# A change to a kernel

A Trainium2 kernel in raw Bass. Each change is traced through the code before it is run; then its result is given, and at the end why.

## The inputs

From the reference program:

~~~python
kernel_name = 'mk_gnn_resnorm_d2_gnn_r32_1cd0ec'
~~~

The reference program's inputs, by name, type and shape:

~~~text
x: float32 [3125, 128]
src: int32 [100000]
dst: int32 [100000]
edge_weight: float32 [100000]
L0_gnn_Ws: float32 [2, 128, 128]
L0_gnn_bs: float32 [2, 128]
L0_gnn_Wn: float32 [2, 128, 128]
L0_gnn_bn: float32 [2, 128]
L0_gnn_Wa: float32 [2, 256]
L0_gnn_ba: float32 [2]
L0_gnn_gamma: float32 [2, 128]
L0_gnn_beta: float32 [2, 128]
L1_gnn_kernel: float32 [128, 128]
L1_gnn_bias: float32 [128]
~~~

## The kernel

This version passes the check below. Parts that the changes do not touch are left out, as marked.

~~~python
from contextlib import ExitStack
import concourse.bass as bass
from concourse import mybir
ALU = mybir.AluOpType
ACT = mybir.ActivationFunctionType
AX = mybir.AxisListType
F32 = mybir.dt.float32
F16 = mybir.dt.float16
BF16 = mybir.dt.bfloat16
I32 = mybir.dt.int32
U8 = mybir.dt.uint8
EPS_NORM = 1e-5
EPS_SCORE = 1e-6
ROUND = float(3 << 22)
def gnn_kernel(nc, x, src, dst, edge_weight, Ws, bs, Wn, bn, Wa, ba, gamma, beta, kernel1, bias1, out, all_edges=None):
    N, D = x.shape
    E = src.shape[0]
    L = Ws.shape[0]
    P = 125
    T = N // P
    K = E // P
    assert N == P * T and E == P * K and D == 128
    PASSES = L + 1
    all_edges = E if all_edges is None else all_edges
    PER_BANK = 4
    BANKFULS = -(-T // PER_BANK)
    NW = D + 2
    ONE, B = D, D + 1
    WIN = 2
    GW = 25
    GP = 26
    KEYS = WIN * T
    COLS = -(-N // (WIN * P))
    GROUPS = -(-N // (WIN * GW))
    SLOTS = 128
    HV = 128
    BLOCK = 32
    NBLK = E // BLOCK
    LASTB = (E - SLOTS) // BLOCK
    SPLIT = [(0, 10), (10, 20), (20, 25)]
    CW = COLS * P * WIN
# ... lines 42 to 47 stand in the diff
        def sem(name):
# ... lines 49 to 55 stand in the diff
        edgesT = sb("edgesT", [128, 5, COLS * 5 * GP], BF16)
        hot = sb("hot", [128, 2, HV + KEYS, GP], BF16)
        iota_rep = sb("iota_rep", [128, HV, GP], BF16)
        arena = sb("arena", [128, 20352])
        wideN = sb("wideN", [D, L, NW])
# ... lines 61 to 64 left out
        biasN = sb("biasN", [P, L, NW])
        biasS = sb("biasS", [P, L, D])
        ba_b = sb("ba_b", [P, L])
# ... lines 68 to 74 stand in the diff
        ones16 = sb("ones16", [P, 1], BF16)
        hcur = sb("hcur", [P, 2, 2, D])
        part = sb("part", [128, 1])
# ... lines 78 to 95 stand in the diff
                self.at = 0
            def __call__(self, parts, n):
                self.at += n
                assert self.at <= 20352
                return flat[0:parts, self.at - n:self.at]
        cmp_ = flat[0:P, 0:T * COLS * P // 2 + 1].bitcast(BF16)[:, 0:T * COLS * P].rearrange("p (b w) -> p b w", b=T)
        cut = Carve()
        fetched = cut(P, COLS * 3 * SLOTS).bitcast(I32).rearrange("p (c f e) -> p c f e", c=COLS, f=3)
        e_f = [cut(P, COLS * SLOTS).rearrange("p (c e) -> p c e", c=COLS) for _ in range(4)]
        e_16 = [cut(P, COLS * SLOTS // 2).bitcast(BF16).rearrange("p (c e) -> p c e", c=COLS) for _ in range(5)]
        C = flat[0:P, 0:-(-T * CW // 4)].bitcast(U8)[:, 0:T * CW].rearrange("p (r c) -> p r c", r=T)
        cut = Carve()
        W = [cut(P, T * 2 * P).rearrange("p (r c) -> p r c", r=T) for _ in range(2)]
        WT = [cut(P, T * P).rearrange("p (r q) -> p r q", r=T) for _ in range(2)]
        cut = Carve()
        src_i = cut(P, K).bitcast(I32)
        dst_i = cut(P, K).bitcast(I32)
        wgt = cut(P, K)
        src_hl = cut(P, 2 * K).rearrange("p (j k) -> p j k", j=2)
        dst_tl = cut(P, 2 * K).rearrange("p (j k) -> p j k", j=2)
        onehot = cut(P, T * P).rearrange("p (t q) -> p t q", t=T)
        oh_row = cut(P, P)
        oh_blk = cut(P, T)
        oh_s = cut(P, T)
        msg = cut(P, D)
# ... lines 121 to 137 stand in the diff
        assert NBLK == P * T
        node_table = nc.dram_tensor("node_table", [N, NW], F32).ap()
# ... lines 140 to 142 left out
        blocks = nc.dram_tensor("edge_blocks", [LASTB + 1, 3 * SLOTS], I32).ap()
        x_in_s = sem("x_loaded")
        w_in = sem("weights_loaded")
        samp_in = sem("samples_loaded")
# ... lines 147 to 151 left out
        wide_ok = sem("wide_weights_ready")
        dchain = sem("vector_chain")
# ... lines 154 to 162 stand in the diff
        fetch_in = sem("edges_fetched")
        prep_ok = sem("edge_arrays_ready")
# ... lines 165 to 168 left out
        xt_ps = sem("x_transposed")
# ... lines 170 to 175 left out
        new_x = sem("features_ready")
        A_hot = sem("C_onehots_ready")
        A_bank = sem("C_banks_ready")
        A_ev = sem("C_banks_copied")
# ... lines 180 to 182 left out
        B_ev = [sem(f"sums_copied{l}") for l in range(L)]
# ... lines 184 to 192 left out
        x0_in = sem("input_reloaded")
        x1_out = sem("x1_written")
        x1_in = sem("x1_loaded")
        g_in = sem("general_edges_loaded")
        g_idx = [sem(f"g_indices{l}") for l in range(PASSES)]
        g_go = [sem(f"g_go{l}") for l in range(PASSES)]
        g_rows = [sem(f"g_rows{l}") for l in range(PASSES)]
        g_score = [sem(f"g_score{l}") for l in range(PASSES)]
        g_hot = [sem(f"g_hot{l}") for l in range(PASSES)]
        g_oh = [sem(f"g_onehot{l}") for l in range(PASSES)]
        g_msg = [sem(f"g_messages{l}") for l in range(PASSES)]
        g_used = [sem(f"g_chunks_done{l}") for l in range(PASSES)]
# ... lines 205 to 239 stand in the diff
            body(0, 0, 5, 0)
            body(1, 1, 5, 1)
            with eng.Fori(0, (LAST - 2) // 2) as i:
                body(i * 2 + 2, 0, 5, 2)
                body(i * 2 + 3, 1, 5, 2)
            for s in range(2 + 2 * ((LAST - 2) // 2), LAST):
                body(s, s % 2, 5, 2)
            body(LAST, LAST % 2, LAST_G, 2)
# ... lines 248 to 265 left out
        def products_in(ng, g):
            at, found = -1, []
            for kind, a, b in column_items(ng, 1):
                if kind == "build":
                    at = a
                elif kind == "product" and at == g:
                    found.append(a)
# ... lines 273 to 286 stand in the diff
            if l < L:
                sp.wait_ge(nb_sb, (NBU + BANKFULS) * (l + 1))
                sp.dma_start(node_table.rearrange(hl, t=T), NB).then_inc(tab, 16)
                sp.wait_ge(a_sb, BANKFULS * (l + 1))
                sp.dma_start(a_table.rearrange("(o n) d -> o (n d)", o=1), ab[0:1, 0:N]).then_inc(tab, 16)
            else:
                sp.wait_ge(h_sb, BANKFULS)
                sp.dma_start(h_table.rearrange(tiles, p=P), so[:]).then_inc(tab, 16)
# ... lines 295 to 301 stand in the diff
            fast = is_fast(sp)
            for l in range(PASSES):
# ... lines 304 to 318 stand in the diff
            nc.gpsimd.iota(wins, pattern=[[1, COLS * P]], base=0, channel_multiplier=0, allow_small_or_imprecise_dtypes=True).then_inc(wins_ok, 1)
            nc.gpsimd.iota(small_i[:], pattern=[[1, D]], base=0, channel_multiplier=0).then_inc(iotas, 1)
            nc.gpsimd.iota(part_i[:], pattern=[[0, 1]], base=0, channel_multiplier=1).then_inc(iotas, 1)
            nc.gpsimd.iota(win_i[:], pattern=[[WIN * P, COLS]], base=0, channel_multiplier=WIN).then_inc(iotas, 1)
            nc.gpsimd.memset(edgesT[:].rearrange("q a w -> q (a w)").bitcast(I32), 0).then_inc(reps, 1)
            nc.gpsimd.iota(iota_rep[:], pattern=[[1, HV], [0, GP]], base=0, channel_multiplier=0, allow_small_or_imprecise_dtypes=True).then_inc(reps, 1)
            pool.wait_ge(blocks_out, 48)
            pool.wait_ge(bidx_ok, 1)
# ... lines 327 to 332 stand in the diff
                    pool.wait_ge(tab, 32 * (l + 1) if l < L else 32 * L + 16)
                    with pool.Fori(0, K) as k:
                        pool.wait_ge(g_idx[l], k * 2 + 2)
                        pool.wait_ge(g_msg[l], k + 1)
                        pool.sem_inc(g_go[l], 1)
                        if l < L:
                            pool.indirect_dma_start(rows, None, node_table, bass.IndirectOffsetOnAxis(gidx, 0)).then_inc(g_rows[l], 16)
# ... lines 340 to 353 stand in the diff
                for k in range(JT):
                    last = pe.matmul(ps[0:P, 2 * (j % 2) + k // 3, (k % 3) * (D + 1):(k % 3 + 1) * (D + 1)],
# ... lines 356 to 362 stand in the diff
            pe.sem_inc(C_o, FREE_O)
            def build(G, slot, i):
                w0, w1 = SPLIT[i]
                pe.wait_ge(C_hot, G + 1)
                pe.wait_ge(C_ev, G * 3 + (i + 1))
                for w in range(w0, w1):
                    for j in range(3):
                        last = pe.matmul(ps[:, i, (w - w0) * KEYS:(w - w0 + 1) * KEYS], HI[:, slot, :, w],
                                         KW[:, slot, :, j, w], start=(j == 0), stop=(j == 2))
                last.then_inc(C_bank, 1)
            def turn(par, q, k, evacs, n, bank):
                pe.wait_ge(C_ev, evacs)
                pe.wait_ge(C_tev, n + 1)
                for r in span(q):
                    last = pe.transpose(ps[0:P, bank, (r % PER_BANK) * P:(r % PER_BANK + 1) * P],
                                        W[par][:, r, k * P:(k + 1) * P], ident[0:P, 0:P])
                last.then_inc(C_t, 1)
            def product(sp, par, q, ks, turned):
# ... lines 381 to 385 left out
                for k in range(ks):
                    last = pe.matmul(ps[:, 5 + q % 3, 0:n], hcur[:, par, k, :],
# ... lines 388 to 405 left out
            for q in range(BANKFULS):
                for r in span(q):
                    last = pe.transpose(ps[0:P, q, (r % PER_BANK) * D:(r % PER_BANK + 1) * D], accT[:, r * P:(r + 1) * P], ident[:])
                last.then_inc(C_back, 1)
        def general_products(pe, l):
            def chunk(k, first):
                pe.wait_ge(g_oh[l], k + 1)
                pe.wait_ge(g_msg[l], k + 2)
                for t in range(T):
                    last = pe.matmul(ps[0:P, t // PER_BANK, (t % PER_BANK) * D:(t % PER_BANK + 1) * D], onehot[:, t, :], msg,
                                     start=(first and t % PER_BANK == 0), stop=False, skip_group_check=True)
                if l < L:
                    last = pe.matmul(ps[0:P, 7, 0:T], oh_row, oh_s, start=first, stop=False, skip_group_check=True)
                last.then_inc(g_used[l], 1)
            pe.sem_inc(g_used[l], 1)
            chunk(0, True)
            with pe.Fori(1, K) as k:
# ... lines 423 to 428 stand in the diff
                for c in range(COLS):
                    last = pe.matmul(ps[0:P, 7, c:c + 1], cmp_[:, b, c * P:(c + 1) * P], ones16[:],
                                     start=(b == 0 and c == 0), stop=False, skip_group_check=True)
            last.then_inc(cnt_ok, 1)
# ... lines 433 to 441 stand in the diff
                pe.wait_ge(xt_sv, 4 * (l + 1))
                pe.wait_ge(xt_sa, 3 * (l + 1))
                pe.wait_ge(w_in, LOADS)
                if l == L:
                    for q in range(BANKFULS):
                        for t in span(q):
                            last = pe.matmul(ps[0:P, q, (t % PER_BANK) * D:(t % PER_BANK + 1) * D],
                                             xT[:, t * P:(t + 1) * P], kern[:], start=True, stop=True)
                        last.then_inc(nb_ps, 1)
                    return
                pe.wait_ge(wide_ok, L)
                for u in range(U_ALL):
                    if u >= 7:
                        pe.wait_ge(nb_sb, (NBU + BANKFULS) * l + u - 6)
                    if u < NBU:
                        for r in range(3 * u, min(T, 3 * u + 3)):
                            last = pe.matmul(ps[0:P, u % 7, (r % 3) * NW:(r % 3 + 1) * NW], xT[:, r::T], wideN[:, l, :], start=True, stop=True)
                        last.then_inc(nb_ps, 1)
                    elif u < NBU + BANKFULS:
                        for t in span(u - NBU):
                            last = pe.matmul(ps[0:P, u % 7, (t % PER_BANK) * D:(t % PER_BANK + 1) * D], xT[:, t * P:(t + 1) * P],
# ... lines 463 to 472 left out
            for u in range(10):
# ... lines 474 to 478 left out
                for j, c in enumerate(cs):
                    last = pe.transpose(ps[:, u % 7, :].bitcast(BF16)[:, j * 128:j * 128 + P], e_16[a][:, c, :], ident16[0:P, 0:P])
                last.then_inc(et_ps, 1)
            pe.wait_ge(caught_ok, 1)
            pe.wait_ge(bidx_ok, 1)
# ... lines 484 to 499 stand in the diff
                    nodes(l)
                if l < L:
                    pe.wait_ge(nb_sb, (NBU + BANKFULS) * (l + 1))
                    pe.wait_ge(a_sb, BANKFULS * (l + 1))
                else:
# ... lines 505 to 528 stand in the diff
                act.wait_ge(C_bank, G * 3 + (i + 1 + FREE_C))
                n = (w1 - w0) * WIN
                c0 = g * GC + WIN * w0
                nc.scalar.copy(W[par][:, :, c0:c0 + n], ps[0:P, i, 0:n * T].rearrange("p (c r) -> p r c", r=T)).then_inc(C_ev, 1)
            def turn(sp, q, k, n, bank):
                act.wait_ge(C_t, n + (1 + FREE_T))
                act.wait_ge(C_o, sp * 7 + (q + 1))
                m = len(span(q))
                nc.scalar.copy(WT[k][:, q * PER_BANK:q * PER_BANK + m, :],
                               ps[0:P, bank, 0:m * P].rearrange("p (r c) -> p r c", c=P)).then_inc(C_tev, 1)
# ... lines 539 to 556 left out
        def _(act):
# ... lines 558 to 590 left out
            for u in range(10):
# ... lines 592 to 594 left out
                nc.scalar.copy(edgesT[:, a, c0 * 5 * GP:c1 * 5 * GP].rearrange("q (c g w) -> q c g w", g=5, w=GP)[:, :, :, 0:GW],
                               ps[:, u % 7, :].bitcast(BF16)[:, 0:(c1 - c0) * 128].rearrange("q (c w) -> q c w", w=128)[:, :, 0:P]
# ... lines 597 to 616 stand in the diff
                    with act.If(fast == 0):
# ... lines 618 to 652 stand in the diff
                nc.vector.tensor_tensor(KEY[:, slot], gathered(1, G).to_broadcast([128, KEYS, GP]), iota_rep[:, 0:KEYS, :],
                                        ALU.is_equal).then_inc(C_key, 1)
# ... lines 655 to 661 stand in the diff
                part = accT[:, q * PER_BANK * P:q * PER_BANK * P + n]
                dve.wait_ge(C_o, sp * 7 + (q + 1 + FREE_O))
                dve.wait_ge(C_add, sp * 7 + (q + 1))
                nc.vector.tensor_tensor(part, part, ps[:, 5 + q % 3, 0:n], ALU.add).then_inc(C_add, 1)
            def column(s, par, ng, behind):
                for g in range(ng):
                    build(s * 5 + g, (par + g) % 2)
                    if g and behind:
                        for q in products_in(ng, g - 1):
                            add(s - 1, q)
                    if g == 0 and behind == 2:
                        for q in products_in(5, 4):
                            add(s - 2, q)
            columns_loop(dve, column)
            for q in products_in(LAST_G, LAST_G - 1):
                add(LAST - 1, q)
            for q in range(BANKFULS):
                add(LAST, q)
        def general_sums(dve, l):
            def link(ins):
                ins.then_inc(g_chain, 1)
                g_steps[0] += 1
                dve.wait_ge(g_chain, g_steps[0])
# ... lines 685 to 694 left out
            with dve.Fori(0, K) as k:
# ... lines 696 to 698 left out
                nc.vector.tensor_scalar(oh_row, iota_f[0:P, 0:P], row[:, bass.ds(k, 1)], None, ALU.is_equal).then_inc(g_hot[l], 1)
                nc.vector.tensor_scalar(oh_blk, iota_f[0:P, 0:T], blk[:, bass.ds(k, 1)], None, ALU.is_equal).then_inc(g_hot[l], 1)
                dve.wait_ge(g_hot[l], k * 2 + 2)
                nc.vector.tensor_tensor(onehot, oh_row.unsqueeze(1).to_broadcast([P, T, P]), oh_blk.unsqueeze(2).to_broadcast([P, T, P]),
                                        ALU.mult).then_inc(g_oh[l], 1)
                if l < L:
                    dve.wait_ge(g_score[l], k + 1)
                    nc.vector.tensor_scalar(oh_s, oh_blk, score, None, ALU.mult)
                    nc.vector.tensor_scalar(msg, rows[:, 0:D], score, None, ALU.mult).then_inc(g_msg[l], 1)
                else:
# ... lines 709 to 720 stand in the diff
            def link(ins):
# ... lines 722 to 731 stand in the diff
            nc.vector.memset(ones16[:], 1.0).then_inc(consts, 1)
# ... lines 733 to 738 stand in the diff
            link(nc.vector.tensor_copy(first_t[:], win_i[:]))
            link(nc.vector.tensor_scalar(ident[:], iota_f[:], part[:], None, ALU.is_equal))
            link(nc.vector.tensor_copy(ident16[:], ident[:]))
            dve.sem_inc(consts, 1)
            dve.wait_ge(cnt_ok, 1)
            link(nc.vector.tensor_scalar(bidx_f[:], ps[0:P, 7, 0:COLS], -1.0, 0.0, ALU.add, ALU.max))
# ... lines 745 to 752 stand in the diff
                nc.vector.tensor_scalar(wa1_rep[:, l, :], wa1_rep[:, l, :], wa1[:, l:l + 1], None, ALU.mult).then_inc(wide_ok, 1)
            def nodes(l):
                for q in range(0, BANKFULS, 2):
                    n = len(span(q)) * P
                    dve.wait_ge(xt_ps, l * BANKFULS + q + 1)
                    nc.vector.tensor_copy(xT[:, q * PER_BANK * P:q * PER_BANK * P + n], ps[:, q, 0:n]).then_inc(xt_sv, 1)
# ... lines 759 to 783 left out
            nc.vector.tensor_scalar(f0, f3, WIN * WIN / 4, 0.0, ALU.is_lt, ALU.add, accum_out=caught[:]).then_inc(caught_ok, 1)
# ... lines 785 to 788 left out
            link(nc.vector.tensor_tensor(f1, w, e_16[2], ALU.subtract))
            nc.vector.tensor_copy(e_16[3], f1).then_inc(prep_ok, 1)
            dve.wait_ge(prep_ok, 4)
            link(nc.vector.tensor_tensor(f2, f1, e_16[3], ALU.subtract))
# ... lines 793 to 808 stand in the diff
                    nodes(l)
# ... lines 810 to 861 stand in the diff
    import numpy as _np
# ... lines 863 to 867 left out
    for name in _INS:
        a = _np.ascontiguousarray(inputs[name])
        arrays[f"in_{name}_dram"] = a
        args.append(nc.dram_tensor(f"in_{name}_dram", a.shape, _mybir.dt.from_np(a.dtype), kind="ExternalInput").ap())
# ... lines 872 to 875 left out
~~~

## The check

Each version is built for the chip and then run in the instruction-level simulator with its race detector on. The run must end, and the outputs must be finite and agree with the reference within bounds. A version can fail by a data race, a semaphore race, a deadlock, NaN or inf, wrong values, a read of memory that it has not written, or a refusal by the build. The simulator fills memory that was never written with NaN and refuses most reads of bytes that still belong to an earlier tile. The race detector takes semaphore waits and drains, with what follows from them, as order. Queue order serves between TensorE's matmuls and transposes, except in the row-tile case below; on another engine it does not order a compute instruction's write after an earlier compute instruction's read, whatever the distance. It also counts as data races, when nothing orders them, two engines on one PSUM bank and 32-partition quadrant, reads included; two matmuls from different row tiles of one tiling mode into one bank and quadrant; and two Pool instructions in which different Q7 cores both read or both write the same 16 partitions, the cores being counted from each operand's start partition. A wait on an engine's compute instruction covers its earlier compute instructions. Most reads of SBUF or PSUM bytes last written under another tensor's name are refused, padding included.

## Change 1, to the kernel above

~~~diff
--- before.py
+++ after.py
@@ -42,6 +42,7 @@
     GC = GW * WIN
     JT = 5
     JC = JT * P
+    READY = [-(-(j + 1) * JC // GC) for j in range(T // JT)]
     with ExitStack() as ctx:
         def sb(name, shape, dt=F32):
             return ctx.enter_context(nc.sbuf_tensor(name, shape, dt))
@@ -49,7 +50,7 @@
             return ctx.enter_context(nc.semaphore(name))
         ps = ctx.enter_context(nc.psum_tensor("ps", [128, 8, 512], F32))
         xs = sb("xs", [P, T, D])
-        xa = sb("xa", [128, T * (D + 1)])
+        xa = sb("xa", [128, T * D])
         nb = sb("nb", [128, 4056])
         so = sb("so", [P, T, D])
         ab = sb("ab", [P, T * D])
@@ -68,7 +69,12 @@
         gam = sb("gam", [P, L, D])
         bet = sb("bet", [P, L, D])
         bi1 = sb("bi1", [P, D])
-        st = sb("st", [P, 3, T])
+        den = sb("den", [P, T])
+        stats = sb("stats", [P, JT, 6])
+        mv = sb("mv", [P, 2, JT, 2])
+        veps = sb("veps", [P, 2, JT])
+        rstd = sb("rstd", [P, 2, JT])
+        minus_half = sb("minus_half", [P, JT])
         ident = sb("ident", [128, 128])
         ident16 = sb("ident16", [128, 128], BF16)
         ones = sb("ones", [P, 1])
@@ -78,18 +84,18 @@
         caught = sb("caught", [P, 1])
         fast_i = sb("fast_i", [1, 1], I32)
         xT = xa[:, 0:N]
-        agg = xa[0:P, :].rearrange("p (t d) -> p t d", d=D + 1)
         accum = xa[0:P, 0:T * D].rearrange("p (t d) -> p t d", d=D)
         NB = nb[0:P, 0:T * NW].rearrange("p (t d) -> p t d", d=NW)
         accT = xa[:, 0:N]
-        x_in = nb[0:P, 0:T * D].rearrange("p (t d) -> p t d", d=D)
         KW = nb[:, 0:3 * KEYS * GP].bitcast(BF16).rearrange("q (s k j w) -> q s k j w", s=2, j=3, w=GP)
         tmp = ab[:].rearrange("p (t d) -> p t d", d=D)
         HI = hot[:, :, 0:HV, :]
         KEY = hot[:, :, HV:HV + KEYS, :]
         hotf = hot[:].rearrange("q s v w -> q (s v w)").bitcast(F32)
-        S = [hotf[0:P, j * JC:(j + 1) * JC] for j in range(2)]
-        PR = [hotf[0:P, (2 + j) * JC:(3 + j) * JC] for j in range(2)]
+        x_in = hotf[0:P, 0:T * D].rearrange("p (t d) -> p t d", d=D)
+        score_bufs = sb("score_bufs", [P, 3 * JC])
+        S = [score_bufs[:, j * JC:(j + 1) * JC] for j in range(2)]
+        PR = [score_bufs[:, 2 * JC:3 * JC], nb[0:P, T * NW:T * NW + JC]]
         flat = arena[:]
         class Carve:
             def __init__(self):
@@ -121,17 +127,18 @@
         rows = cut(P, NW)
         a_dst = cut(P, 1)
         score = cut(P, 1)
+        general_scores = cut(P, T)
         gidx = cut(P, 1).bitcast(I32)
         aidx = cut(P, 1).bitcast(I32)
         iota_f = sb("iota_f", [128, D])
         small_i = sb("small_i", [128, D], I32)
         part_i = sb("part_i", [128, 1], I32)
-        wa2 = sb("wa2", [D, L, D])
-        prod = sb("prod", [D, D])
+        wa2 = nb[:, 0:L * D].rearrange("q (l d) -> q l d", l=L)
+        prod = nb[:, L * D:(L + 1) * D]
+        samp_i = nb[0:P, (L + 1) * D:(L + 1) * D + T * BLOCK].bitcast(I32).rearrange("p (b e) -> p b e", b=T)
         wins = ab[:, 0:COLS * P // 2 + 1].bitcast(F16)[:, 0:COLS * P]
         win_i = sb("win_i", [P, COLS], I32)
         first_t = sb("first_t", [P, COLS])
-        samp_i = sb("samp_i", [P, T, BLOCK], I32)
         samp = sb("samp", [P, T])
         bidx_f = sb("bidx_f", [P, COLS])
         bidx = sb("bidx", [P, COLS], I32)
@@ -154,9 +161,7 @@
         caught_ok = sem("caught_counted")
         h_sb = sem("h_copied")
         C_h = sem("h_rows_copied")
-        C_out = sem("sums_in_hl_places")
         C_back = sem("sums_transposed")
-        agg_ok = sem("sums_over_edges_ready")
         cmp_ok = sem("comparisons_ready")
         cnt_ok = sem("block_counts_ready")
         bidx_ok = sem("block_indices_ready")
@@ -205,35 +210,58 @@
         g_chain = sem("g_vector_chain")
         pre_gelu = sem("pre_gelu_ready")
         gelu_ok = sem("gelu_ready")
-        cen_ok = sem("centred_ready")
-        sq_ok = sem("squares_ready")
-        var_ok = sem("variance_ready")
-        std_ok = sem("deviation_ready")
+        half_ok = sem("minus_half_ready")
+        stats_ok = sem("statistics_ready")
+        rstd_ok = sem("rstd_ready")
+        fin_ok = sem("output_rows_ready")
         out_ok = sem("out_written")
         block = ctx.enter_context(nc.Block())
         tiles = "(t p) d -> p t d"
         hl = "(p t) d -> p t d"
         LOADS = 16 * (9 * L + 2)
-        NORMS = [[l] for l in range(L)] + [[L + 1]]
-        NORMS[L - 1].append(L)
+        NJ = T // JT
+        USES = [range(l * NJ, (l + 1) * NJ + (NJ if l == L - 1 else 0)) for l in range(L)]
+        USES.append(range(USES[-1].stop, USES[-1].stop + BANKFULS))
         g_steps = [0]
         def is_fast(eng):
             eng.wait_ge(flag_ok, 1)
             return eng.value_load(fast_i[0:1, 0:1], min_val=0, max_val=1)
-        def groups_loop(eng, body):
-            with eng.Fori(0, GROUPS // 2) as i:
-                body(i * 2, 0)
-                body(i * 2 + 1, 1)
-            if GROUPS % 2:
-                body(GROUPS - 1, (GROUPS - 1) % 2)
-        def steps_loop(eng, l, body, before=None):
+        RUN = 8
+        def steps_loop(eng, step, hook, group=None, group_last=False):
             for j in range(T // JT):
-                if before:
-                    before(j)
-                body(j * T, j, 0, (j * T) % 2, True)
-                with eng.Fori(0, T // 2) as i:
-                    body(i * 2 + (j * T + 1), j, i * 2 + 1, (j * T + 1) % 2, False)
-                    body(i * 2 + (j * T + 2), j, i * 2 + 2, (j * T + 2) % 2, False)
+                G = READY[j]
+                hook(j, 0)
+                extra = group is not None and j + 1 < T // JT and READY[j + 1] - G > 12
+                if extra and not group_last:
+                    group(G, G % 2)
+                step(j * T, j, 0, (j * T) % 2, True)
+                if extra and group_last:
+                    group(G, G % 2)
+                G += extra
+                for h in range(3):
+                    hook(j, h + 1)
+                    n, r = j * T + 1 + h * RUN, 1 + h * RUN
+                    if group is None or j + 1 == T // JT:
+                        with eng.Fori(0, RUN // 2) as i:
+                            for u in range(2):
+                                step(i * 2 + (n + u), j, i * 2 + (r + u), (n + u) % 2, False)
+                    else:
+                        with eng.Fori(0, RUN // 4) as i:
+                            for u in range(2):
+                                if not group_last:
+                                    group(i * 2 + (G + u), (G + u) % 2)
+                                for m in range(2 * u, 2 * u + 2):
+                                    step(i * 4 + (n + m), j, i * 4 + (r + m), (n + m) % 2, False)
+                                if group_last:
+                                    group(i * 2 + (G + u), (G + u) % 2)
+                        G += RUN // 2
+                hook(j, 4)
+        def first_groups(eng, group):
+            with eng.Fori(0, READY[0] // 2) as i:
+                group(i * 2, 0)
+                group(i * 2 + 1, 1)
+            for G in range(READY[0] // 2 * 2, READY[0]):
+                group(G, G % 2)
         LAST = COLS - 1
         LAST_G = GROUPS - 5 * LAST
         def columns_loop(eng, body):
@@ -273,14 +301,14 @@
             return found
         def span(q):
             return range(q * PER_BANK, min(T, (q + 1) * PER_BANK))
-        FREE_A, FREE_AEV = 4, 6
+        FREE_A, FREE_AEV = 4, 3
         FREE_B = 2
         FREE_C, FREE_CEV, FREE_T, FREE_TEV, FREE_O, FREE_ADD = 4, 3, 14, 2, 7, 7
         NBU = -(-T // 3)
         U_ALL = NBU + 2 * BANKFULS
         def general_loads(sp, l):
             if l == 0:
-                sp.wait_ge(A_ev, 3 * GROUPS + FREE_AEV)
+                sp.wait_ge(A_ev, 3 * READY[0] + FREE_AEV)
                 sp.dma_start(src_i, src.rearrange("(p k) -> p k", k=K)).then_inc(g_in, 16)
                 sp.dma_start(dst_i, dst.rearrange("(p k) -> p k", k=K)).then_inc(g_in, 16)
                 sp.dma_start(wgt, edge_weight.rearrange("(p k) -> p k", k=K)).then_inc(g_in, 16)
@@ -295,7 +323,7 @@
             sp.wait_ge(tab, 32 * (l + 1) if l < L else 32 * L + 16)
         @block.sync
         def _(sp):
-            sp.dma_start(samp_i[:], dst.rearrange("(p b e) -> p b e", b=T, e=BLOCK)).then_inc(samp_in, 16)
+            sp.dma_start(samp_i, dst.rearrange("(p b e) -> p b e", b=T, e=BLOCK)).then_inc(samp_in, 16)
             for f, a in enumerate((src, dst, edge_weight.bitcast(I32))):
                 over = bass.AP(a.tensor, 0, [[BLOCK, LASTB + 1], [1, SLOTS]])
                 sp.dma_start(blocks[:, f * SLOTS:(f + 1) * SLOTS], over).then_inc(blocks_out, 16)
@@ -304,15 +332,17 @@
                 with sp.If(fast == 0):
                     general_loads(sp, l)
                 if l == L - 1:
-                    sp.wait_ge(agg_ok, l + 1)
+                    sp.wait_ge(pre_gelu, l * T // JT)
                     sp.dma_start(x_in, x.rearrange(tiles, p=P)).then_inc(x0_in, 16)
-                    sp.wait_ge(new_x, L)
+                    sp.wait_ge(new_x, L * T // JT)
                     sp.dma_start(x1_table.rearrange(tiles, p=P), xs[:]).then_inc(x1_out, 16)
                     sp.wait_ge(x1_out, 16)
                     sp.dma_start(tmp, x1_table.rearrange(hl, t=T)).then_inc(x1_in, 16)
-            sp.wait_ge(new_x, PASSES)
-            sp.dma_start(out.rearrange(hl, t=T), so[:]).then_inc(out_ok, 16)
-            sp.wait_ge(out_ok, 16)
+            for q in range(BANKFULS):
+                t = span(q)
+                sp.wait_ge(fin_ok, q + 1)
+                sp.dma_start(out.rearrange(hl, t=T)[:, t.start:t.stop, :], so[:, t.start:t.stop, :]).then_inc(out_ok, 16)
+            sp.wait_ge(out_ok, 16 * BANKFULS)
             sp.wait_ge(blocks_out, 48)
         @block.gpsimd
         def _(pool):
@@ -327,6 +357,8 @@
             for c in range(COLS):
                 pool.indirect_dma_start(fetched[:, c].rearrange("p f e -> p (f e)"), None, blocks,
                                         bass.IndirectOffsetOnAxis(bidx[:, c:c + 1], 0)).then_inc(fetch_in, 16)
+            nc.gpsimd.memset(minus_half[:], -0.5).then_inc(half_ok, 1)
+            pool.wait_ge(half_ok, 1)
             fast = is_fast(pool)
             for l in range(PASSES):
                 with pool.If(fast == 0):
@@ -340,14 +372,27 @@
                             pool.indirect_dma_start(a_dst, None, a_table, bass.IndirectOffsetOnAxis(aidx, 0)).then_inc(g_rows[l], 16)
                         else:
                             pool.indirect_dma_start(rows[:, 0:D], None, h_table, bass.IndirectOffsetOnAxis(gidx, 0)).then_inc(g_rows[l], 16)
+                for m in USES[l]:
+                    pool.wait_ge(stats_ok, m + 1)
+                    nc.gpsimd.tensor_tensor(rstd[:, m % 2, :], veps[:, m % 2, :], minus_half[:], ALU.pow).then_inc(rstd_ok, 1)
         def nb_row(r, c0, c1):
             if isinstance(r, int):
                 return NB[:, r, c0:c1]
             return nb[0:P, 0:T * NW].rearrange("p (t d) -> p t d", d=NW)[:, bass.ds(r, 1), c0:c1].rearrange("p o d -> p (o d)")
-        def attention_products(pe, l):
+        def count_group_on(pe):
+            def group(G, slot):
+                pe.wait_ge(A_hot, G + 1)
+                for i, (w0, w1) in enumerate(SPLIT):
+                    pe.wait_ge(A_ev, G * 3 + (i + 1))
+                    for w in range(w0, w1):
+                        last = pe.matmul(ps[:, 4 + i, (w - w0) * KEYS:(w - w0 + 1) * KEYS], HI[:, slot, :, w],
+                                         KEY[:, slot, :, w], start=True, stop=True)
+                    last.then_inc(A_bank, 1)
+            return group
+        def attention_products(pe, l, group):
             pe.sem_inc(B_mm[l], FREE_B)
-            def before(j):
-                if j >= 2:
+            def hook(j, h):
+                if h == 0 and j >= 2:
                     pe.wait_ge(B_ev[l], j - 1)
             def step(n, j, r, slot, first):
                 pe.wait_ge(B_p[l], n + 1 + FREE_B)
@@ -356,7 +401,7 @@
                                      PR[slot][:, k * P:(k + 1) * P], nb_row(r, 0, D + 1),
                                      start=(first and k % 3 == 0), stop=False, skip_group_check=True)
                 last.then_inc(B_mm[l], 1)
-            steps_loop(pe, l, step, before)
+            steps_loop(pe, step, hook, group)
         def last_products(pe):
             pe.sem_inc(C_bank, FREE_C)
             pe.sem_inc(C_t, FREE_T)
@@ -423,6 +468,7 @@
                 chunk(k, False)
         @block.tensor
         def _(pe):
+            count_group = count_group_on(pe)
             pe.wait_ge(consts, 1)
             for b in range(T):
                 pe.wait_ge(cmp_ok, b + 1)
@@ -433,9 +479,9 @@
             def nodes(l):
                 pe.wait_ge(x_in_s, 16)
                 pe.wait_ge(consts, 2)
-                if l:
-                    pe.wait_ge(new_x, l)
                 for q in range(BANKFULS):
+                    if l:
+                        pe.wait_ge(new_x, (l - 1) * NJ + span(q)[-1] // JT + 1)
                     for t in span(q):
                         last = pe.transpose(ps[:, q, (t % PER_BANK) * P:(t % PER_BANK + 1) * P], xs[:, t, :], ident[0:P, 0:P])
                     last.then_inc(xt_ps, 1)
@@ -484,16 +530,7 @@
             pe.matmul(ps[0:1, 7, 0:1], caught[:], ones[:], start=True, stop=True).then_inc(sum_ps, 1)
             pe.wait_ge(et_sb, 10)
             pe.sem_inc(A_bank, FREE_A)
-            def count_group(G, slot):
-                pe.wait_ge(A_hot, G + 1)
-                for i, (w0, w1) in enumerate(SPLIT):
-                    pe.wait_ge(A_ev, G * 3 + (i + 1))
-                    for w in range(w0, w1):
-                        last = pe.matmul(ps[:, 3 * slot + i, (w - w0) * KEYS:(w - w0 + 1) * KEYS], HI[:, slot, :, w],
-                                         KEY[:, slot, :, w], start=True, stop=True)
-                    last.then_inc(A_bank, 1)
-            groups_loop(pe, count_group)
-            pe.wait_ge(A_ev, 3 * GROUPS + FREE_AEV)
+            first_groups(pe, count_group)
             fast = is_fast(pe)
             for l in range(PASSES):
                 if l:
@@ -505,24 +542,39 @@
                     pe.wait_ge(h_sb, BANKFULS)
                 with pe.If(fast == 1):
                     if l < L:
-                        attention_products(pe, l)
+                        attention_products(pe, l, count_group if l == 0 else None)
                     else:
                         last_products(pe)
                 with pe.If(fast == 0):
                     general_products(pe, l)
-        def attention_scores(act, l):
+        def gelu(act, l, j):
+            act.wait_ge(pre_gelu, l * NJ + j + 1)
+            u = accum[:, j * JT:(j + 1) * JT, :]
+            nc.scalar.activation(u, u, ACT.Gelu).then_inc(gelu_ok, 1)
+        def count_copies_on(act):
+            def group(G, slot):
+                for i, (w0, w1) in enumerate(SPLIT):
+                    act.wait_ge(A_bank, G * 3 + (i + 1 + FREE_A))
+                    n = (w1 - w0) * WIN
+                    nc.scalar.copy(C[:, :, bass.ds(G * GC + WIN * w0, n)] if not isinstance(G, int) else
+                                   C[:, :, G * GC + WIN * w0:G * GC + WIN * w0 + n],
+                                   ps[0:P, 4 + i, 0:n * T].rearrange("p (c r) -> p r c", r=T)).then_inc(A_ev, 1)
+            return group
+        def attention_scores(act, l, group):
+            def hook(j, h):
+                if h == 2 and j:
+                    gelu(act, l, j - 1)
             def step(n, j, r, slot, first):
                 act.wait_ge(B_p[l], n + 1)
                 nc.scalar.activation(S[slot], ab[:, j * JC:(j + 1) * JC], ACT.Sigmoid, bias=nb_row(r, B, B + 1)).then_inc(B_s[l], 1)
             act.wait_ge(nb_sb, (NBU + BANKFULS) * (l + 1))
             act.wait_ge(a_sb, BANKFULS * (l + 1))
-            if l == 0:
-                act.wait_ge(A_bank, 3 * GROUPS + FREE_A)
-            steps_loop(act, l, step)
+            steps_loop(act, step, hook, group, group_last=True)
+            gelu(act, l, NJ - 1)
         def last_copies(act):
             act.sem_inc(C_ev, FREE_CEV)
             act.sem_inc(C_tev, FREE_TEV)
-            act.wait_ge(agg_ok, L)
+            act.wait_ge(new_x, L * NJ)
             act.wait_ge(h_sb, BANKFULS)
             def build(G, g, par, i):
                 w0, w1 = SPLIT[i]
@@ -597,20 +649,15 @@
                                .rearrange("q c (g w) -> q c g w", w=GW)).then_inc(et_sb, 1)
             act.sem_inc(A_ev, FREE_AEV)
             act.wait_ge(prep_ok, 5)
-            def count_copies(G, slot):
-                for i, (w0, w1) in enumerate(SPLIT):
-                    act.wait_ge(A_bank, G * 3 + (i + 1 + FREE_A))
-                    n = (w1 - w0) * WIN
-                    nc.scalar.copy(C[:, :, bass.ds(G * GC + WIN * w0, n)],
-                                   ps[0:P, 3 * slot + i, 0:n * T].rearrange("p (c r) -> p r c", r=T)).then_inc(A_ev, 1)
-            groups_loop(act, count_copies)
+            count_copies = count_copies_on(act)
+            first_groups(act, count_copies)
             fast = is_fast(act)
             for l in range(PASSES):
                 if l:
                     nodes(l)
                 with act.If(fast == 1):
                     if l < L:
-                        attention_scores(act, l)
+                        attention_scores(act, l, count_copies if l == 0 else None)
                     else:
                         last_copies(act)
                 if l < L:
@@ -618,35 +665,100 @@
                         with act.Fori(0, K) as k:
                             act.wait_ge(g_rows[l], k * 32 + 32)
                             nc.scalar.activation(score, rows[:, B:B + 1], ACT.Sigmoid, bias=a_dst).then_inc(g_score[l], 1)
-                    act.wait_ge(pre_gelu, l + 1)
-                    nc.scalar.activation(tmp, tmp, ACT.Gelu).then_inc(gelu_ok, 1)
-                for i in NORMS[l]:
-                    act.wait_ge(cen_ok, i + 1)
-                    if l < L:
-                        nc.scalar.activation(accum, xs[:], ACT.Square).then_inc(sq_ok, 1)
-                    else:
-                        nc.scalar.activation(xs[:], so[:], ACT.Square).then_inc(sq_ok, 1)
-                    act.wait_ge(var_ok, i + 1)
-                    nc.scalar.activation(st[:, 2, :], st[:, 1, :], ACT.Sqrt).then_inc(std_ok, 1)
-        def attention_weights(dve, l):
+                        for j in range(NJ):
+                            gelu(act, l, j)
+        def statistics(dve, link, y, m, n):
+            for t in range(n):
+                last = nc.vector.bn_stats(stats[:, t, :], y[:, t, :])
+            link(last)
+            for t in range(n):
+                last = nc.vector.bn_aggr(mv[:, m % 2, t, :], stats[:, t, :])
+            link(last)
+            nc.vector.tensor_scalar(veps[:, m % 2, :], mv[:, m % 2, :, 1], EPS_NORM, None, ALU.add).then_inc(stats_ok, 1)
+        def normalise(dve, y, m, n):
+            dve.wait_ge(rstd_ok, m + 1)
+            for t in range(n):
+                last = nc.vector.tensor_scalar(y[:, t, :], y[:, t, :], mv[:, m % 2, t, 0:1], rstd[:, m % 2, t:t + 1],
+                                               ALU.subtract, ALU.mult)
+            return last
+        def finish_mean(dve, link, l, j, parts, banks_free):
+            u = accum[:, j * JT:(j + 1) * JT, :]
+            for sums, scores, t, n in parts:
+                last = nc.vector.tensor_scalar(den[:, t:t + n], scores, EPS_SCORE, None, ALU.add)
+            link(last)
+            d = den[:, parts[0][2]:parts[0][2] + JT]
+            link(nc.vector.reciprocal(d, d))
+            for sums, scores, t, n in parts:
+                last = nc.vector.tensor_tensor(accum[:, t:t + n, :], sums, den[:, t:t + n].unsqueeze(2).to_broadcast([P, n, D]), ALU.mult)
+            link(last)
+            if banks_free is not None:
+                dve.sem_inc(banks_free, 1)
+            nc.vector.tensor_tensor(u, u, so[:, j * JT:(j + 1) * JT, :], ALU.add).then_inc(pre_gelu, 1)
+        def use_of(l, j, second):
+            return USES[l][2 * j + second] if l == L - 1 else USES[l][j]
+        def finish_residual(dve, link, l, j):
+            x_j, u = xs[:, j * JT:(j + 1) * JT, :], accum[:, j * JT:(j + 1) * JT, :]
+            dve.wait_ge(gelu_ok, l * NJ + j + 1)
+            link(nc.vector.tensor_tensor(x_j, x_j, u, ALU.add))
+            statistics(dve, link, x_j, use_of(l, j, 0), JT)
+        def finish_norm(dve, link, l, j):
+            x_j = xs[:, j * JT:(j + 1) * JT, :]
+            link(normalise(dve, x_j, use_of(l, j, 0), JT))
+            link(nc.vector.tensor_tensor(x_j, x_j, gam[:, l, :].unsqueeze(1).to_broadcast([P, JT, D]), ALU.mult))
+            last = nc.vector.tensor_tensor(x_j, x_j, bet[:, l, :].unsqueeze(1).to_broadcast([P, JT, D]), ALU.add)
+            if l < L - 1:
+                last.then_inc(new_x, 1)
+                return
+            link(last)
+            dve.wait_ge(x0_in, 16)
+            link(nc.vector.tensor_tensor(x_j, x_j, x_in[:, j * JT:(j + 1) * JT, :], ALU.add))
+            statistics(dve, link, x_j, use_of(l, j, 1), JT)
+        def finish_outer(dve, l, j):
+            if l == L - 1:
+                normalise(dve, xs[:, j * JT:(j + 1) * JT, :], use_of(l, j, 1), JT).then_inc(new_x, 1)
+        def gathered(a, G):
+            if isinstance(G, int):
+                return edgesT[:, a, G * GP:(G + 1) * GP].unsqueeze(1)
+            return edgesT[:, a, bass.ds(G * GP, GP)].unsqueeze(1)
+        def count_onehots_on(dve):
+            def group(G, slot):
+                dve.wait_ge(A_bank, G * 3 + 1)
+                nc.vector.tensor_tensor(HI[:, slot], gathered(0, G).to_broadcast([128, HV, GP]), iota_rep[:], ALU.is_equal)
+                nc.vector.tensor_tensor(KEY[:, slot], gathered(1, G).to_broadcast([128, KEYS, GP]), iota_rep[:, 0:KEYS, :],
+                                        ALU.is_equal).then_inc(A_hot, 1)
+            return group
+        def attention_weights(dve, l, link, group):
             dve.sem_inc(B_p[l], FREE_B)
-            def copy_sums(j):
+            def mean(j):
                 dve.wait_ge(B_mm[l], (j + 1) * T + FREE_B)
-                nc.vector.tensor_copy(agg[:, j * JT:j * JT + 3, :], ps[0:P, 2 * (j % 2), 0:3 * (D + 1)].rearrange("p (t d) -> p t d", d=D + 1))
-                nc.vector.tensor_copy(agg[:, j * JT + 3:j * JT + 5, :], ps[0:P, 2 * (j % 2) + 1, 0:2 * (D + 1)]
-                                      .rearrange("p (t d) -> p t d", d=D + 1)).then_inc(B_ev[l], 1)
-            def before(j):
-                if j:
-                    copy_sums(j - 1)
+                parts = []
+                for b, t, n in ((2 * (j % 2), j * JT, 3), (2 * (j % 2) + 1, j * JT + 3, 2)):
+                    v = ps[0:P, b, 0:n * (D + 1)].rearrange("p (t d) -> p t d", d=D + 1)
+                    parts.append((v[:, :, 0:D], v[:, :, D], t, n))
+                finish_mean(dve, link, l, j, parts, B_ev[l])
+            def hook(j, h):
+                if h == 0 and group is not None:
+                    dve.wait_ge(A_ev, 3 * READY[j] + FREE_AEV)
+                if h == 1 and j:
+                    if j > 1:
+                        finish_outer(dve, l, j - 2)
+                    mean(j - 1)
+                if h == 3 and j:
+                    finish_residual(dve, link, l, j - 1)
+                if h == 4 and j:
+                    finish_norm(dve, link, l, j - 1)
             def step(n, j, r, slot, first):
                 dve.wait_ge(B_s[l], n + 1)
                 dve.wait_ge(B_mm[l], n + 1)
                 c = C[:, r, j * JC:(j + 1) * JC] if isinstance(r, int) else C[:, bass.ds(r, 1), j * JC:(j + 1) * JC].rearrange("p o c -> p (o c)")
                 nc.vector.tensor_tensor(PR[slot], S[slot], c, ALU.mult).then_inc(B_p[l], 1)
-            steps_loop(dve, l, step, before)
-            copy_sums(T // JT - 1)
-            dve.wait_ge(B_ev[l], T // JT)
-        def last_onehots(dve, gathered):
+            steps_loop(dve, step, hook, group)
+            finish_outer(dve, l, NJ - 2)
+            mean(NJ - 1)
+            finish_residual(dve, link, l, NJ - 1)
+            finish_norm(dve, link, l, NJ - 1)
+            finish_outer(dve, l, NJ - 1)
+        def last_onehots(dve):
             dve.sem_inc(C_add, FREE_ADD)
             def build(G, slot):
                 dve.wait_ge(C_bank, G * 3 + 1)
@@ -655,7 +767,7 @@
                 nc.vector.tensor_tensor(HI[:, slot], gathered(0, G).to_broadcast([128, HV, GP]), iota_rep[:], ALU.is_equal)
                 dve.wait_ge(C_key, G + 1)
                 nc.vector.tensor_tensor(KW[:, slot], KEY[:, slot].unsqueeze(2).to_broadcast([128, KEYS, 3, GP]),
-                                        edgesT[:, 2:5, bass.ds(G * GP, GP)].unsqueeze(1).to_broadcast([128, KEYS, 3, GP]),
+                                        (edgesT[:, 2:5, G * GP:(G + 1) * GP] if isinstance(G, int) else edgesT[:, 2:5, bass.ds(G * GP, GP)]).unsqueeze(1).to_broadcast([128, KEYS, 3, GP]),
                                         ALU.mult).then_inc(C_hot, 1)
             def add(sp, q):
                 n = len(span(q)) * P
@@ -709,12 +821,18 @@
                     dve.wait_ge(g_rows[l], k * 16 + 16)
                     nc.vector.tensor_scalar(msg, rows[:, 0:D], wgt[:, bass.ds(k, 1)], None, ALU.mult).then_inc(g_msg[l], 1)
             dve.wait_ge(g_used[l], K + 1)
+            if l == L:
+                dve.sem_inc(C_back, BANKFULS)
+                return
             for q in range(BANKFULS):
                 t = span(q)
-                target = agg[:, t.start:t.stop, 0:D] if l < L else so[:, t.start:t.stop, :]
-                link(nc.vector.tensor_copy(target, ps[0:P, q, 0:len(t) * D].rearrange("p (t d) -> p t d", d=D)))
-            if l < L:
-                link(nc.vector.tensor_copy(agg[:, :, D], ps[0:P, 7, 0:T]))
+                nc.vector.tensor_copy(accum[:, t.start:t.stop, :], ps[0:P, q, 0:len(t) * D].rearrange("p (t d) -> p t d", d=D))
+            link(nc.vector.tensor_copy(general_scores, ps[0:P, 7, 0:T]))
+            for j in range(NJ):
+                finish_mean(dve, link, l, j, [(accum[:, j * JT:(j + 1) * JT, :], general_scores[:, j * JT:(j + 1) * JT], j * JT, JT)], None)
+                finish_residual(dve, link, l, j)
+                finish_norm(dve, link, l, j)
+                finish_outer(dve, l, j)
         @block.vector
         def _(dve):
             steps = [0]
@@ -722,10 +840,6 @@
                 ins.then_inc(dchain, 1)
                 steps[0] += 1
                 dve.wait_ge(dchain, steps[0])
-            def spread(v):
-                return v.unsqueeze(2).to_broadcast([P, T, D])
-            def along(v):
-                return v.unsqueeze(1).to_broadcast([P, T, D])
             dve.wait_ge(wins_ok, 1)
             dve.wait_ge(samp_in, 16)
             link(nc.vector.tensor_scalar(samp[:], samp_i[:, :, 0], 1.0 / WIN, None, ALU.mult))
@@ -733,6 +847,7 @@
             for b in range(T):
                 nc.vector.tensor_scalar(cmp_[:, b, :], wins, samp[:, b:b + 1], None, ALU.is_gt).then_inc(cmp_ok, 1)
             link(nc.vector.memset(ones[:], 1.0))
+            link(nc.vector.memset(mv[:].rearrange("p a t c -> p (a t c)"), 0.0))
             dve.wait_ge(iotas, 3)
             link(nc.vector.tensor_copy(iota_f[:], small_i[:]))
             link(nc.vector.tensor_copy(part[:], part_i[:]))
@@ -745,8 +860,8 @@
             nc.vector.tensor_scalar(bidx[:], bidx_f[:], float(LASTB), None, ALU.min).then_inc(bidx_ok, 1)
             dve.wait_ge(w_in, LOADS)
             for l in range(L):
-                link(nc.vector.tensor_tensor_reduce(prod[:], wideN[:, l, 0:D], wa2[:, l, :], 1.0, 0.0, ALU.mult, ALU.add, wideN[:, l, B:B + 1]))
-                link(nc.vector.tensor_tensor_reduce(prod[0:P], biasN[:, l, 0:D], wa2[0:P, l, :], 1.0, 0.0, ALU.mult, ALU.add, biasN[:, l, B:B + 1]))
+                link(nc.vector.tensor_tensor_reduce(prod, wideN[:, l, 0:D], wa2[:, l, :], 1.0, 0.0, ALU.mult, ALU.add, wideN[:, l, B:B + 1]))
+                link(nc.vector.tensor_tensor_reduce(prod[0:P, :], biasN[:, l, 0:D], wa2[0:P, l, :], 1.0, 0.0, ALU.mult, ALU.add, biasN[:, l, B:B + 1]))
                 link(nc.vector.memset(wideN[:, l, ONE:ONE + 1], 0.0))
                 link(nc.vector.memset(biasN[:, l, ONE:ONE + 1], 1.0))
                 link(nc.vector.memset(wa1_rep[:, l, :], 1.0))
@@ -793,16 +908,10 @@
             nc.vector.tensor_copy(e_16[4], f2).then_inc(prep_ok, 1)
             dve.wait_ge(sum_ps, 1)
             nc.vector.tensor_scalar(fast_i[:], ps[0:1, 7, 0:1], float(all_edges), None, ALU.is_equal).then_inc(flag_ok, 1)
-            def gathered(a, G):
-                return edgesT[:, a, bass.ds(G * GP, GP)].unsqueeze(1)
             dve.wait_ge(et_sb, 10)
             dve.wait_ge(reps, 2)
-            def count_onehots(G, slot):
-                dve.wait_ge(A_bank, G * 3 + 1)
-                nc.vector.tensor_tensor(HI[:, slot], gathered(0, G).to_broadcast([128, HV, GP]), iota_rep[:], ALU.is_equal)
-                nc.vector.tensor_tensor(KEY[:, slot], gathered(1, G).to_broadcast([128, KEYS, GP]), iota_rep[:, 0:KEYS, :],
-                                        ALU.is_equal).then_inc(A_hot, 1)
-            groups_loop(dve, count_onehots)
+            count_onehots = count_onehots_on(dve)
+            first_groups(dve, count_onehots)
             fast = is_fast(dve)
             for l in range(PASSES):
                 if l:
@@ -810,52 +919,31 @@
                 if l == L:
                     dve.wait_ge(h_sb, BANKFULS)
                     link(nc.vector.memset(accT, 0.0))
+                linked = steps[0]
                 with dve.If(fast == 1):
                     if l < L:
-                        attention_weights(dve, l)
+                        attention_weights(dve, l, link, count_onehots if l == 0 else None)
                     else:
-                        last_onehots(dve, gathered)
-                        for q in range(BANKFULS):
-                            t = span(q)
-                            dve.wait_ge(C_back, q + 1)
-                            last = nc.vector.tensor_copy(so[:, t.start:t.stop, :], ps[0:P, q, 0:len(t) * D].rearrange("p (t d) -> p t d", d=D))
-                        last.then_inc(C_out, 1)
-                        dve.wait_ge(C_out, 1)
+                        last_onehots(dve)
+                linked = steps[0] - linked
                 with dve.If(fast == 0):
                     general_sums(dve, l)
-                dve.sem_inc(agg_ok, 1)
-                if l < L:
-                    link(nc.vector.tensor_scalar(st[:, 0, :], agg[:, :, D], EPS_SCORE, None, ALU.add))
-                    link(nc.vector.reciprocal(st[:, 0, :], st[:, 0, :]))
-                    link(nc.vector.tensor_tensor(tmp, agg[:, :, 0:D], spread(st[:, 0, :]), ALU.mult))
-                    link(nc.vector.tensor_tensor(tmp, tmp, so[:], ALU.add))
-                    dve.sem_inc(pre_gelu, 1)
-                    dve.wait_ge(gelu_ok, l + 1)
-                    link(nc.vector.tensor_tensor(xs[:], xs[:], tmp, ALU.add))
-                    y, norms = xs[:], NORMS[l]
-                else:
-                    dve.wait_ge(x1_in, 16)
-                    link(nc.vector.tensor_tensor(so[:], so[:], along(bi1[:]), ALU.add))
-                    link(nc.vector.scalar_tensor_tensor(so[:], so[:], 0.0, tmp, ALU.max, ALU.add))
-                    y, norms = so[:], NORMS[l]
-                for i in norms:
-                    if l == L - 1 and i == norms[-1]:
-                        dve.wait_ge(x0_in, 16)
-                        link(nc.vector.tensor_tensor(y, y, x_in, ALU.add))
-                    link(nc.vector.tensor_reduce(st[:, 0, :], y, AX.X, ALU.add))
-                    link(nc.vector.tensor_scalar(st[:, 0, :], st[:, 0, :], -1.0 / D, None, ALU.mult))
-                    nc.vector.tensor_tensor(y, y, spread(st[:, 0, :]), ALU.add).then_inc(cen_ok, 1)
-                    dve.wait_ge(sq_ok, i + 1)
-                    link(nc.vector.tensor_reduce(st[:, 1, :], accum if l < L else xs[:], AX.X, ALU.add))
-                    link(nc.vector.tensor_scalar(st[:, 1, :], st[:, 1, :], 1.0 / D, EPS_NORM, ALU.mult, ALU.add))
-                    dve.sem_inc(var_ok, 1)
-                    dve.wait_ge(std_ok, i + 1)
-                    link(nc.vector.reciprocal(st[:, 0, :], st[:, 2, :]))
-                    link(nc.vector.tensor_tensor(y, y, spread(st[:, 0, :]), ALU.mult))
-                    if l < L and i == norms[0]:
-                        link(nc.vector.tensor_tensor(y, y, along(gam[:, l, :]), ALU.mult))
-                        link(nc.vector.tensor_tensor(y, y, along(bet[:, l, :]), ALU.add))
-                dve.sem_inc(new_x, 1)
+                    if linked:
+                        dve.sem_inc(dchain, linked)
+            dve.wait_ge(x1_in, 16)
+            for q in range(BANKFULS + 1):
+                if q < BANKFULS:
+                    t = span(q)
+                    m, n = USES[L][q], len(t)
+                    y = so[:, t.start:t.stop, :]
+                    dve.wait_ge(C_back, q + 1)
+                    link(nc.vector.tensor_tensor(y, ps[0:P, q, 0:n * D].rearrange("p (t d) -> p t d", d=D),
+                                                 bi1[:].unsqueeze(1).to_broadcast([P, n, D]), ALU.add))
+                    link(nc.vector.scalar_tensor_tensor(y, y, 0.0, tmp[:, t.start:t.stop, :], ALU.max, ALU.add))
+                    statistics(dve, link, y, m, n)
+                if q:
+                    t = span(q - 1)
+                    normalise(dve, so[:, t.start:t.stop, :], USES[L][q - 1], len(t)).then_inc(fin_ok, 1)
 _INS = ['x', 'src', 'dst', 'edge_weight', 'L0_gnn_Ws', 'L0_gnn_bs', 'L0_gnn_Wn', 'L0_gnn_bn', 'L0_gnn_Wa', 'L0_gnn_ba',
         'L0_gnn_gamma', 'L0_gnn_beta', 'L1_gnn_kernel', 'L1_gnn_bias']
 def kernel(**inputs):
~~~

### Trace

1. Hunks in order.
- READY is added; xa shrinks to T*D; st gives way to den, stats, mv, veps, rstd, minus_half.
- agg goes; x_in moves from nb to hot; S and PR[0] get score_bufs, PR[1] the tail of nb; general_scores joins the arena.
- wa2, prod and samp_i move into nb.
- C_out, agg_ok, cen_ok, sq_ok, var_ok, std_ok go; half_ok, stats_ok, rstd_ok, fin_ok come; USES replaces NORMS.
- steps_loop gains hooks and count groups; groups_loop becomes first_groups; FREE_AEV goes from 6 to 3.
- sync: waits on pre_gelu, new_x and fin_ok; the output leaves per bankful.
- Pool: pow of veps into rstd.
- PE: count groups use banks 4 to 6; nodes(l) waits new_x per bankful.
- ACT: gelu per chunk inside the score loop.
- DVE: mean, residual and norm per chunk of JT=5 rows; dchain is balanced by linked.

2. Sizes. steps_loop covers 1+3*8 = 25 rows, which fits T=25, N=3125, NJ=5. COLS=13, GROUPS=63, KEYS=50, JC=625, GC=50, READY=[13,25,38,50,63]. BANKFULS=7. Then x_in needs 3200 words of hot's 4628. PR[1] is nb words 3250 to 3875, below 4056. Everything fits.

3. Do the interleaved groups add up? At j=0, READY[1]-13 = 12, no extra, and three blocks of 4 give 25. At j=1 the difference is 13, so one extra and 12 more give 38; j=2 reaches 50; j=3, with an extra, 63. Slot (G+u)%2 holds because i*2 is even. The count closes.

4. Can the groups deadlock? DVE group G waits A_bank 3G+1 with offset 4, so groups up to G-2 are done. PE group G at bank 4+i waits A_ev 3G+i+1 with offset 3, so copy i of group G-1 is done. ACT issues that copy after the two steps of its own pair, and those need B_p two steps back. DVE builds group G before its steps, needing only G-2. No cycle appears. C for chunk j is guarded by `dve.wait_ge(A_ev, 3 * READY[j] + FREE_AEV)`.

5. nb aliases. wa2 and prod occupy words below (L+1)*D, samp_i the next 800. Could NB be written while they are read? The samp read is linked, and the wa2 reads are linked before wide_ok; PE's `pe.wait_ge(wide_ok, L)` precedes the products that fill NB. The load lines of wa2 are left out; nothing printed shows trouble.

6. x_in in hot. The DMA waits `sp.wait_ge(pre_gelu, l * T // JT)` at l=L-1. With L=2 that is 5, the last mean of layer 0. By then DVE has passed A_ev 3*63+3, so PE's reads of hot are finished. At l=L the one-hot writes follow the x_in adds, which go through link. With L=2 this closes.

7. PSUM between layers. Layer sums of chunk j sit in banks 2*(j%2) and the next: chunk 4 in banks 0 and 1. The readers are DVE's `mean`, which takes v = ps[0:P, b, ...] with b=0 and b=1 for j=4. In attention_weights the order at the end is: steps of j=4, hook(4,4) with finish_norm(3), `finish_outer(dve, l, NJ - 2)`, then `mean(NJ - 1)`, whose first wait is B_mm >= 5*25+FREE_B. So DVE reads banks 0 and 1 late, after the 125th step's matmuls, and after a whole finish_norm(3).

8. What does PE do after its 125th step? It leaves the If (general_products is skipped when fast is 1), goes to l=1 and calls nodes(1). Formerly `pe.wait_ge(new_x, l)` held it until DVE had finished the whole layer, hence had read all sums. Now the waits are x_in_s 16 and consts 2, long met, then for q=0 new_x >= (1-1)*5 + 3//5 + 1 = 1. The write is `pe.transpose(ps[:, q, ...], xs[:, t, :], ident...)`, into bank 0 for q=0, bank 1 for q=1 (new_x >= 2).

9. When is new_x 1 reached? With l=0 < L-1, finish_norm(0) increments it in hook(1,4). finish_norm(1) gives 2 in hook(2,4), and finish_norm(2) gives 3 in hook(3,4). PE's 125th step needs PR of step 124, which DVE writes after hook(3,4). So when PE comes out of the loop, new_x is already at least 3, and neither q=0 nor q=1 is held.

10. Is there another wait that makes PE follow mean(4)? Its only B_ev wait is the hook `if h == 0 and j >= 2: pe.wait_ge(B_ev[l], j - 1)`, at most 3 at j=4, covering means 0 to 2. Mean(3), banks 2 and 3, runs in hook(4,1), before the later steps PE waits for through B_p, so it is ordered. Mean(4) makes B_ev 5, and no printed PE wait asks for that. After `if l:` nodes(l) follows directly, and all of nodes up to the first transpose is printed.

11. So PE's transposes into bank 0 (rows 0 to 3) and bank 1 have no order against DVE's reads of scores and sums in banks 0 and 1, same partitions. On the likely timing PE goes first, DVE being occupied with finish_norm(3), and overwrites the chunk 4 sums. The Trainium skill's PSUM page says the chip does not arbitrate between two engines on one bank and quadrant, and a guard is due by bank. If L were 1, new_x comes from finish_outer instead, the first two chunks again before mean(4), and the same race stands.

12. Remaining places. xT bankful q covers xa words up to 500(q+1), within rows t < 4q+4, whose accum chunks are finished once new_x reaches the waited value. mv and veps alternate by m%2, and links between uses cover the unlinked normalise in finish_outer. Pool's rstd[m%2] rewrite follows stats_ok, which DVE raises after the normalise two uses back. Output DMAs follow fin_ok per bankful. dchain is raised by linked in the slow branch. No second fault appears.

13. Weighing: the missing order between mean(4) and the transposes of the next nodes is met on every fast run, at the change from layer 0 to the next. Wrong values would follow, but the detector should report the two accesses to bank 0 first. The forecast is a data race on PSUM banks 0 and 1.

Verdict before the run: it fails with a data race (chance of passing: 6 in 100).

### Result

The version failed with a data race.

~~~text
PsumBankConflict: PSUM bank conflict (core 0): DVE READ(ps) and the earlier PE WRITE(ps) both use PSUM bank 0, partitions 0-31, and nothing orders them: the earlier instruction is PE instruction #2677 and engine DVE is only synchronized with PE instructions through #2673.
Prior Instruction I-3121 :  PE Matmult out=[dt.float32@ps_set+375:[[4096, 128], [1, 125]]] in=[dt.float32@ident_set:[[128, 125], [1, 125]], dt.float32@xs_set+384:[[3200, 125], [1, 128]]] start_tensor_calc=True stop_tensor_calc=True is_transpose=True tile_size=(128, 128) tile_position=(0, 0)  update:S[x_transposed]++1
Current Instruction I-11216 : DVE TensorScalarPtr wait:S[attention_steps_done0]>=127 out=[dt.float32@den_set+20:[[25, 125], [1, 3]]] in=[dt.float32@ps_set+128:[[4096, 125], [129, 3]], 0.000001] op0=AluOpType.add reverse0=False op1=AluOpType.bypass reverse1=False apply_transpose=False is_tensor_scalar_addr=False is_scalar_tensor_tensor=False is_tensor_tensor_scan=False negate_second_output=False 
~~~

## Trying a fix

Steps 7 to 11 found this fault. PE instruction #2677 lies past the #2673 that DVE knows through its B_mm wait (127 = 5*25+FREE_B): a transpose of nodes(1) into bank 0. DVE's read into den_set+20 is mean(4). PE has to wait for B_ev[l] to reach NJ.

~~~diff
--- before.py
+++ after.py
@@ -403,4 +403,5 @@
                 last.then_inc(B_mm[l], 1)
             steps_loop(pe, step, hook, group)
+            pe.wait_ge(B_ev[l], NJ)
         def last_products(pe):
             pe.sem_inc(C_bank, FREE_C)
~~~

B_ev[l] rises once per mean, after the linked PSUM reads, so NJ covers banks 0 and 1 in both layers. Mean(4) needs only PE's finished 125 steps, so no cycle arises. The wait sits inside the fast branch; the slow one raises new_x after all its copies. The remaining risk is a later fault in the last layer or in the reuse of xa, hot or nb that the early stop hid. Chance of passing: 84 in 100.

The patched version passed the check.

The run bears out the cause: with PE held for the fifth mean, the conflict is gone and none follows it. The patched version was not run on a chip. The patch cures the fault. It gives up the overlap of the next layer's first transposes with the fifth mean. The forecast's "Mean(4) needs only PE's finished 125 steps" is false: DVE's order also puts it behind `gelu_ok` and `rstd_ok`, though neither makes a cycle. "Both layers" assumes L=2.

## Why change 1 failed

The deciding rule is in the message and in the Trainium skill's PSUM page: two engines on one bank and quadrant need an order. In the passing kernel `pe.wait_ge(new_x, l)` protected the sums, because `new_x` rose once, after the whole layer. The fault is one that a chip can meet (not run): unread sums can be overwritten, or `PSUM_COLLISION` raised.

The trace in hindsight. Steps 7 to 10 decided it, and they hold: the late `mean(NJ - 1)`, the `new_x` threshold of 1 against a value of at least 3, and the missing wait for the fifth `B_ev`. The recounts of READY, the thresholds 1 and 2, and the hot and nb extents hold too.

Step 5 rested on the left-out load of `wa2`, as it said. Step 4 is inexact about ACT: it issues the copies of an extra group after one step, and those of the first READY[0] groups before any step; neither makes a cycle. Step 6 assumed L=2, which the message does not settle: layer 0 fits both cases that steps 9 and 11 treat. The result confirms step 11 for bank 0; for bank 1 no run reported the conflict. The pass of the patched version supports steps 4 to 6 and 12 in the simulator only, and no message shows a run of the slow branch.

To carry over. When a semaphore raised once per layer becomes one raised per chunk, list everything the old wait also guarded, here the PSUM banks whose last chunk of sums was read late, and check that each reuse is still ordered after the last reader, by a wait of its own or through other waits.
